# A change to a kernel

A Trainium2 kernel in raw Bass. Each change is traced through the code before it is run; then its result is given, and at the end why.

## The inputs

From the reference program:

~~~python
kernel_name = 'mk_xattn_seq_d2_seqx_r4_8b6be6'
~~~

The reference program's inputs, by name, type and shape:

~~~text
x: float32 [2, 512, 512]
ctx_1024: float32 [2, 1024, 256]
pos_1xS: int32 [1, 512]
mask_BxS_ik0: int32 [2, 512]
L0_xattn_ln_in_w: float32 [512]
L0_xattn_ln_post_attn_w: float32 [512]
L0_xattn_ln_post_cross_w: float32 [512]
L0_xattn_v_qkv: float32 [512, 1536]
L0_xattn_l_qkv: float32 [512, 1536]
L0_xattn_v_dense: float32 [512, 512]
L0_xattn_l_dense: float32 [512, 512]
L0_xattn_cq_w: float32 [512, 256]
L0_xattn_ckv_w: float32 [256, 512]
L0_xattn_cdense_w: float32 [256, 512]
L0_xattn_v_gate: float32 [512, 1376]
L0_xattn_v_up: float32 [512, 1376]
L0_xattn_v_down: float32 [1376, 512]
L0_xattn_l_gate: float32 [512, 1376]
L0_xattn_l_up: float32 [512, 1376]
L0_xattn_l_down: float32 [1376, 512]
L1_xattn_W_mem: float32 [512, 256]
L1_xattn_W_gate: float32 [512, 1024]
L1_xattn_b_gate: float32 [512]
L1_xattn_norm_w: float32 [512]
~~~

## The kernel

This version passes the check below. Parts that the changes do not touch are left out, as marked.

~~~python
import numpy as np
import concourse.bass as bass
from concourse import mybir
from contextlib import ExitStack
F32 = mybir.dt.float32
F32R = mybir.dt.float32r
BF16 = mybir.dt.bfloat16
I32 = mybir.dt.int32
U32 = mybir.dt.uint32
ALU = mybir.AluOpType
ACT = mybir.ActivationFunctionType
AX = mybir.AxisListType.X
P = 128
B, L, H = 2, 512, 512
T = B * L // P
TB = L // P
# ... lines 17 to 22 left out
M = 1024
MT = M // P
# ... lines 25 to 27 left out
PAIRS = NH // 2
UNITS = B * PAIRS
# ... lines 30 to 36 left out
NORMS = ["in", "cross", "mlp"]
TURNS = [(s, t) for s in NORMS for t in range(T)]
turn_no = {k: i for i, k in enumerate(TURNS)}
SMALL = 16 * (3 + B)
EARLY = [("ctxT", 0), ("ctxT", 1), ("masks", 0), ("ctxT", 2), ("ctxT", 3)]
for n_ in range(4):
    EARLY += [("kT", (n_, 0)), ("kT", (n_, 1))]
    EARLY += [("count", 0)] if n_ == 0 else []
    EARLY += [("actT", n_)] if n_ < 3 else []
# ... lines 46 to 55 left out
def self_attention_steps():
    rows_lag, values_lag = 2, 2
    lead = TB + 5
    n = UNITS * TB
    steps = []
    for x in range(lead + n + values_lag + 6):
        todo = []
        def at_end(what, since):
            u, r = divmod(since, TB)
            if since >= 0 and r == TB - 1 and u < UNITS:
                todo.append((what, u, 0))
        y = x - lead
        v = y - values_lag
        if x < n:
            todo.append(("scores", x // TB, x % TB))
        at_end("max_parts", x - 1)
        if 0 <= y < n:
            todo.append(("probs", y // TB, y % TB))
        if 0 <= v < n and v % 2:
            todo += [("values", v // TB, v % TB - 1), ("values", v // TB, v % TB)]
# ... lines 76 to 78 left out
        if v >= 4 and r == TB - 1 and u < UNITS and u % PAIRS == PAIRS - 1:
            todo.append(("context", u // PAIRS, 0))
        steps.append(todo)
    return steps
def cross_attention_steps():
    lead = CSTEPS + 5
    n = UNITS * CSTEPS
    steps = []
    for x in range(n + lead + 4):
        todo = []
        y = x - lead
        def at(what, since, arg=0):
            u, r = divmod(since, CSTEPS)
            if r == 0 and 0 <= u < UNITS:
                todo.append((what, u, arg))
        at("max_parts", x - CSTEPS)
        if x < n:
            todo.append(("scores", x // CSTEPS, x % CSTEPS))
        if 0 <= y < n:
            todo.append(("probs", y // CSTEPS, y % CSTEPS))
        at("max_rows", x - CSTEPS - 1)
        last = UNITS - 1
        if y - 14 < CSTEPS * last:
            at("turn_back", y - 14)
        for c in range(TB):
            at("values", y - 2 * c - 3, c)
        if y == CSTEPS * last + 10:
            todo.append(("turn_back", last, 0))
        if y == CSTEPS * (PAIRS - 1) + 16:
            todo.append(("context", 0, 0))
        if y == CSTEPS * last + 11:
            todo.append(("context", 1, 0))
        steps.append(todo)
    return steps
def xattn_kernel(nc, x, ctx_in, pos, tt, ln_in_w, ln_attn_w, ln_cross_w, v_qkv, l_qkv, v_dense, l_dense,
# ... lines 114 to 122 left out
    def scratch(name, shape, dt=F32):
        return nc.dram_tensor(name, shape, dt, kind="Internal").ap()
# ... lines 125 to 128 left out
    ck_scr = scratch("ck_scr", [NH, 2, CHD, B * M])
    cv_scr = scratch("cv_scr", [B * M, NH * 32], F32)
    ctx = ExitStack()
    with ctx:
# ... lines 133 to 143 left out
        def area(size):
            at = place[0]
            place[0] += size
            return at
        hs = keep("hs", [P, T, H], F32)
        actT_hi_at = place[0]
        actT_hi = keep("actT_hi", [P, KH, B * L], F32R)
# ... lines 151 to 192 left out
        ctxT_hi = sb_at("ctxT_hi", [P, KC, B * M], F32R, area_a)
        ctxT_lo = sb_at("ctxT_lo", [P, KC, B * M], F32R, area_a + 16 * KB)
# ... lines 195 to 218 left out
        cprobs = [sb_at(f"cprobs{i}", [P, n, L], F32, at)
                  for i, (n, at) in enumerate(((8, area_b), (4, actT_hi_at + 8 * KB), (4, actT_lo_at + 8 * KB)))]
# ... lines 221 to 254 left out
        mcT_hi = mem_at("mcT_hi", [P, KC, B * M], F32R)
        mcT_lo = mem_at("mcT_lo", [P, KC, B * M], F32R)
# ... lines 257 to 267 left out
        attn = mem_at("attn", [P, 2, M], F32, mem2)
# ... lines 269 to 276 left out
        banks = [ps("work0", [P, H]), ps("work1", [P, H]), ps("pair0", [P, 2, H]), ps("pair1", [P, 2, H]),
                 ps("acc0", [P, H]), ps("acc1", [P, H])]
        W0, W1, PR0, PR1, A0, A1, H0, H1, H2, H3 = range(10)
        banks += [pair[:, i, :] for pair in banks[PR0:PR1 + 1] for i in range(2)]
        shared = {PR0: (H0, H1), PR1: (H2, H3), H0: (PR0,), H1: (PR0,), H2: (PR1,), H3: (PR1,)}
# ... lines 282 to 285 left out
        filled_as = {}
        def claim(pe, product, place_):
            n = fills[place_]
            fills[place_] += 1
            assert product not in filled_as, product
            filled_as[product] = (place_, n)
            if n:
                pe.wait_ge(bank_freed[place_], n)
            for other in shared.get(place_, ()):
                if fills[other] > other_seen.get((place_, other), 0):
                    other_seen[(place_, other)] = fills[other]
                    pe.wait_ge(bank_freed[other], fills[other])
            return banks[place_]
        def fill_done(mm, product):
            mm.then_inc(bank_filled[filled_as[product][0]], 1)
        def wait_filled(eng, product):
            place_, n = filled_as[product]
            eng.wait_ge(bank_filled[place_], n + 1)
            return banks[place_]
# ... lines 305 to 307 left out
        def free(ins, product):
            ins.then_inc(bank_freed[filled_as[product][0]], 1)
        def wait_emptied(eng, product):
            place_, n = filled_as[product]
            eng.wait_ge(bank_freed[place_], n + 1)
# ... lines 313 to 332 left out
        hi_done = sem("hi_done")
# ... lines 334 to 337 left out
        xs_done = sem("xs_done")
        by_sin_done = sem("by_sin_done")
        rotated = sem("rotated")
# ... lines 341 to 376 left out
        staged = [("kT", n, m) for n in range(B * M // L) for m in range(KC)]
        staged += [("rotT", c, t) for t in range(T) for c in ("k", "q")]
        staged += [("cqT", b, m) for b in range(B) for m in range(KC)]
# ... lines 380 to 382 left out
        FIRST_FREE = UNITS % SLOTS
# ... lines 384 to 386 left out
        for kind, dmas, row_dmas in (("self", 7, 1), ("cross", 9, 2)):
            for u in range(UNITS):
# ... lines 389 to 395 left out
        EXPERT_PLACES = [(A0, A1), (H0, H1)]
        LATE_TURNS = [("in", t) for t in range(3, T)]
# ... lines 398 to 401 left out
        blocks_of = {cut: [q for q, at in enumerate(FF_BLOCKS) if at[0:3] == cut] for cut in FF_CUTS}
        tiles_of = {(e, f, b): [b * TB + i for i in range(TB)] if e == 0 else list(LAST) for e, f, b in FF_CUTS}
        FF_ORDER = []
        for c, cut in enumerate(FF_CUTS):
            for q in blocks_of[cut]:
                FF_ORDER.append(("block", q))
                if c and q == blocks_of[cut][FF_CUTS[c - 1][0]]:
                    FF_ORDER += [("down", (FF_CUTS[c - 1], t)) for t in tiles_of[FF_CUTS[c - 1]]]
            if cut[0] == 1:
                FF_ORDER.append(("others", cut[1]))
# ... lines 412 to 444 left out
        CROSS_ITEMS = ("scores", "max_rows", "probs", "values", "turn_back", "context")
        CQ_PLACES = [(H0, H2), (A1, A0)]
        MIDDLE = []
        for n in range(T):
            todo = [("dense", n, 0), ("dense", n, 1)]
            if 1 <= n < T - 2 or n == T - 1:
                todo.append(("norm", n - 1, 0))
            if n >= 2:
                todo += [("turn", n - 2, 0), ("turn_low", n - 2, 0)]
            todo.append(("squares", n, 0))
# ... lines 455 to 457 left out
            MIDDLE.append(todo)
# ... lines 459 to 468 left out
        def weight_pieces(cut):
# ... lines 470 to 476 left out
            if fw % P:
                ends.append((fw % P, a + fw // P * H, a + (fw // P + 1) * H))
# ... lines 479 to 504 left out
                w = fw % P
                eng.dma_start(ff_raw[s][0:w, a + full * H:a + (full + 1) * H],
                              down_w[e][f0 + full * P:f0 + fw, :]).then_inc(raw_in[s], 16)
# ... lines 508 to 518 stand in the diff
            cross_steps[4 + KH * (m + 1)].insert(0, ("cq_out", (1, m), 0))
        def cross_prob(u, m, h):
            n = (u * CSTEPS + m) * 2 + h
            i, n = divmod(n % 16, 8)
            return cprobs[0][:, n, :] if i == 0 else cprobs[1 + n // 4][:, n % 4, :]
        def three(pe, acc, stat, mov, first, last):
            s_hi, s_lo = stat
            m_hi, m_lo = mov
# ... lines 527 to 532 stand in the diff
            pe.sem_inc(bank_filled[filled_as[product][0]], 1)
        def free_skipped(eng, product):
            eng.sem_inc(bank_freed[filled_as[product][0]], 1)
        def both(hi, lo, *key):
            return hi[key], lo[key]
        block = ctx.enter_context(nc.Block())
        @block.tensor
# ... lines 540 to 547 stand in the diff
            vision = []
            for what, u in EARLY:
                if what == "ctxT":
                    pe.wait_ge(ctx_in_s[u // 2], 16)
                    acc = claim(pe, ("ctxT", u), u % 2)
# ... lines 553 to 557 left out
                elif what == "masks":
                    pe.wait_ge(mask_rows_done, 1)
                    acc = claim(pe, ("masks",), A1)
# ... lines 561 to 563 left out
                elif what == "count":
                    pe.wait_ge(consts_ready, 2)
                    pe.wait_ge(masks_ready, 1)
                    acc = claim(pe, ("vision_count",), H3)
                    fill_done(pe.matmul(acc[0:1, 0:T], minus_half[:, :], is_v[:, :], start=True, stop=True), ("vision_count",))
                elif what == "load":
                    pe.wait_ge(vision_counted, 1)
                    vision.append(load_count(pe, u))
                elif what == "actT":
                    turn_act("in", u)
                elif what == "kT":
# ... lines 575 to 580 left out
                    acc = claim(pe, ("kT", n, m), (A0, A1)[m])
# ... lines 582 to 584 left out
                    fill_done(mm, ("kT", n, m))
                else:
                    acc = claim(pe, ("cv", u), (H0, H1, H2)[u % 3])
                    for v in range(2):
                        for k in range(KC):
                            cols = slice((2 * u + v) * P, (2 * u + v + 1) * P)
                            mm = three(pe, acc[:, v * C:(v + 1) * C], both(ctxT_hi, ctxT_lo, slice(None), k, cols),
                                       both(ckv_hi, ckv_lo, slice(None), k, slice(C, 2 * C)), k == 0, k == KC - 1)
# ... lines 593 to 600 stand in the diff
            def expert_product(product, t, e, n):
                late = product[0] == "dense" and e == 1 and t >= T - 2
                acc = claim(pe, product, (A1, A0)[t % 2] if late else EXPERT_PLACES[e][n % 2])
                cut = product[1] if product[0] == "qkv" else "dense"
                def multiply():
                    for k in range(KH):
                        mm = three(pe, acc[:, :], both(actT_hi, actT_lo, slice(None), k, slice(t * P, (t + 1) * P)),
# ... lines 608 to 614 left out
                        multiply()
                    with pe.Else():
                        fill_skipped(pe, product)
# ... lines 618 to 623 stand in the diff
                    expert_product(("qkv", c, t, e), t, e, n)
                if c != "v" and ROTATED.index((c, t)) >= 2:
                    turn_rotated(*ROTATED[ROTATED.index((c, t)) - 2])
                if c == "k" and 1 <= t < T - 2:
                    turn_act("in", t + 2)
            work = [0]
            def work_bank():
# ... lines 631 to 638 stand in the diff
                            turn_rotated(*ROTATED[u - 2])
                        elif what == "scores":
                            if r == 0:
# ... lines 642 to 644 left out
                            for n in (2 * r, 2 * r + 1):
                                j, i = divmod(n, TB)
                                product = ("self", "S", u, j, i)
                                acc = claim(pe, product, work_bank())
                                width = max(256, (i + 1) * P)
                                mm = pe.matmul(acc[:, 0:width], qs[0:ONES, j, i * P:(i + 1) * P], ks[0:ONES, j, 0:width],
# ... lines 651 to 653 left out
                            turn_rows("self", u, work_bank())
                        elif what == "probs":
                            if r == 0:
# ... lines 657 to 663 stand in the diff
                                mm = pe.matmul(acc[:, first:L], ks[0:ONES + 2, j, r * P:(r + 1) * P],
                                               qs[0:ONES + 2, j, first:L], start=False, stop=True, skip_group_check=True)
                                fill_done(mm, product)
                        elif what == "values":
                            product = ("self", "PV", u)
                            if r == 0:
                                claim(pe, product, A0)
                            acc = banks[A0]
# ... lines 672 to 682 left out
                        elif what == "turn_back":
                            wait_emptied(pe, ("self", "PV", u))
                            product = ("self", "PVT", u)
                            acc = claim(pe, product, work_bank())
# ... lines 687 to 691 left out
            def turn_rows(kind, u, place_):
                pe.wait_ge(parts_done, u + 1 + (0 if kind == "self" else UNITS))
                product = (kind, "max_rows", u)
                acc = claim(pe, product, place_)
# ... lines 696 to 698 left out
            def turn_heads(kind, b, src, nk, next_bank):
                pe.wait_ge(heads_done, (b + 1) * PAIRS + (0 if kind == "self" else UNITS))
                for i in range(TB):
                    product = (kind, "ctxT", b, i)
                    acc = claim(pe, product, next_bank())
# ... lines 704 to 706 left out
            turns = [0]
            def turn_bank():
                turns[0] += 1
                return (W0, W1, A1)[turns[0] % 3]
            def between(what, u, r):
# ... lines 712 to 715 left out
                elif what == "turn":
                    turn_act("cross", u)
                elif what == "cq":
# ... lines 719 to 728 stand in the diff
                        fill_done(mm, product)
                else:
                    return False
                return True
# ... lines 733 to 738 stand in the diff
                        qs, ks, vs = q_stacks["cross"][slot], k_stacks["cross"][slot], v_stacks["cross"][slot]
                        if what == "scores":
                            if r == 0:
# ... lines 742 to 744 left out
                            acc = claim(pe, product, (PR0, PR1)[r % 2])
# ... lines 746 to 749 left out
                        elif what == "probs":
# ... lines 751 to 753 left out
                            for h, g in enumerate(GROUPS):
                                product = ("cross", "T", u, r, h)
                                acc = claim(pe, product, turn_bank())
                                mm = pe.matmul(acc[:, :], ks[g:g + CROWS + 2, j, c * P:(c + 1) * P],
                                               qs[g:g + CROWS + 2, j, :], start=True, stop=True)
                                fill_done(mm, product)
                        elif what == "max_rows":
# ... lines 761 to 767 stand in the diff
                                for h in range(2):
                                    wait_emptied(pe, ("cross", "T", u, 2 * r + j, h))
                            for j in range(2):
# ... lines 771 to 773 left out
                                                   vs[:, block_no * 32:(block_no + 1) * 32],
                                                   cross_prob(u, 2 * r + j, h), start=(r == 0), stop=(r == TB - 1))
                            if r < TB - 1:
                                mm.then_inc(quads_done, 1)
# ... lines 778 to 786 stand in the diff
                            fill_done(mm, product)
                        elif what == "context":
                            turn_heads("cross", u, cheads_out, KC, turn_bank)
# ... lines 790 to 797 left out
            for n in range(T + 3):
                if n < T:
                    wait_emptied(pe, ("cross", "ctxT", n // TB, n % TB))
                    acc = claim(pe, ("cdense", n), (A0, A1)[n % 2])
                    for k in range(KC):
                        mm = three(pe, acc[:, :], both(actT_hi, actT_lo, slice(None), k, slice(n * P, (n + 1) * P)),
                                   both(cd_hi, cd_lo, slice(None), k, slice(None)), k == 0, k == KC - 1)
                    fill_done(mm, ("cdense", n))
                if n >= 3:
                    turn_act("mlp", n - 3)
            def block_product(q):
# ... lines 809 to 811 left out
                if i == 0 and f == 0 and e == 0:
                    for t in range(b * TB, (b + 1) * TB):
                        wait_emptied(pe, ("actT", "mlp", t))
                product = ("block", q)
                acc = claim(pe, product, (PR0, PR1)[q % 2])
                s, w, n = cut_at[(e, f)][0], block_rows(q), (L, 2 * P)[e]
                for g in range(2):
                    dst = acc[0:w, g, 0:n] if e == 0 else acc[0:w, g, 0:n].rearrange("p (b n) -> p b n", b=B)
                    for k in range(KH):
                        c0 = (2 * k + g) * FS[f] + i * P
                        mm = three(pe, dst, both(ff_hi[s], ff_lo[s], slice(None), slice(c0, c0 + w)),
                                   (tokens(actT_hi, e, k, b), tokens(actT_lo, e, k, b)), k == 0, k == KH - 1)
                fill_done(mm, product)
            def down(cut, t):
                e, f, b = cut
                s, a, qs = cut_at[(e, f)][0], KH * 2 * FS[f], blocks_of[cut]
                at = tiles_of[cut].index(t)
                if at == 0:
# ... lines 830 to 832 left out
                acc = claim(pe, product, (A0, A1)[at % 2])
                for i, q in enumerate(qs):
                    w, (hi, lo), cols = block_rows(q), ring_at(q), slice(at * P, (at + 1) * P)
# ... lines 836 to 839 left out
            def others(f):
# ... lines 841 to 844 left out
                for place_ in (W0, W1):
                    pe.wait_ge(bank_freed[place_], fills[place_])
                for pair in OTHERS:
                    for i in range(nb):
# ... lines 849 to 851 left out
                        for g in range(2):
                            dst = banks[W0][0:w, g * 2 * P:(g + 1) * 2 * P].rearrange("p (b n) -> p b n", b=B)
                            for k in range(KH):
                                c0 = (2 * k + g) * FS[f] + i * P
                                mm = three(pe, dst, both(ff_hi[s], ff_lo[s], slice(None), slice(c0, c0 + w)),
                                           (pair_tokens(actT_hi, k, *pair), pair_tokens(actT_lo, k, *pair)), k == 0, k == KH - 1)
# ... lines 858 to 860 left out
                    for at in range(2):
                        if d:
                            pe.wait_ge(others_added, d)
                        cols = slice(at * P, (at + 1) * P)
                        for i in range(nb):
                            w = min(P, FS[f] - i * P)
                            mm = three(pe, banks[W1][:, :], (other_hi[0:w, i, cols], other_lo[0:w, i, cols]),
# ... lines 868 to 881 left out
            for g in range(KC + 2 * KH):
                product = ("wT", g)
                acc = claim(pe, product, g % 2)
# ... lines 885 to 888 left out
            for t in range(T):
                wait_emptied(pe, ("down", 1 if t in LAST else 0, len(FS) - 1, t))
                acc = claim(pe, ("hsT", t), t % 2)
# ... lines 892 to 897 left out
            for m in range(KC):
                acc = claim(pe, ("G", m), (A0, A1)[m])
# ... lines 900 to 903 left out
            for b in range(B):
                for t in range((b + 1) * TB - 2, (b + 1) * TB):
                    wait_emptied(pe, ("hsT", t))
                for m in range(KC):
                    acc = claim(pe, ("qm", b, m), (PR0, PR1)[m])
                    for k in range(KH):
                        mm = three(pe, acc[:, 0, :], both(wm_hi, wm_lo, slice(None), k, slice(m * P, (m + 1) * P)),
                                   both(actT_hi, actT_lo, slice(None), k, slice(b * L, (b + 1) * L)), k == 0, k == KH - 1)
                    fill_done(mm, ("qm", b, m))
            def turn_context(b):
                pe.wait_ge(mc_in, 16 * (b + 1))
                for g in range(TB):
                    product = ("mcT", b, g)
                    acc = claim(pe, product, (W0, W1)[g % 2])
# ... lines 918 to 923 left out
            for n in range(T + 2):
                if n < T:
# ... lines 926 to 931 left out
                    acc = claim(pe, ("ms", n), (PR0, PR1)[n % 2])
                    for h in range(M // L):
                        c0 = b * M + h * L
# ... lines 935 to 938 left out
                if n >= 2:
                    pe.wait_ge(am_done, n - 1)
                    acc = claim(pe, ("amT", n - 2), W0)
# ... lines 942 to 944 left out
                if 1 <= n <= T:
                    t = n - 1
                    pe.wait_ge(exp_done, t + 1)
                    for h in range(2):
                        acc = claim(pe, ("attnT", t, h), (W1, W0)[h])
# ... lines 950 to 953 left out
                if n >= 2:
# ... lines 955 to 959 left out
                    acc = banks[A1]
# ... lines 961 to 964 left out
                    acc = claim(pe, ("mctx", t), W1)
# ... lines 966 to 969 left out
                if 1 <= n <= T:
                    t = n - 1
                    acc = claim(pe, ("gate", t), A1)
                    for k in range(KH):
                        three(pe, acc[:, :], both(actT_hi, actT_lo, slice(None), k, slice(t * P, (t + 1) * P)),
                              both(wgT_hi, wgT_lo, slice(None), k, slice(None)), k == 0, False)
                    pe.wait_ge(mc_ready, t // TB + 1)
                    acc = claim(pe, ("am", t), A0)
# ... lines 978 to 986 left out
        def _(act):
# ... lines 988 to 998 left out
            def squares(stage, t, product):
# ... lines 1000 to 1003 left out
                before = NORMS.index(stage) * T + t
                if before:
                    act.wait_ge(squares_done, before)
                act.activation(square_out[:, :], hs[:, t, :], ACT.Square,
                               accum_out=sum_sq[:, NORMS.index(stage), t:t + 1]).then_inc(squares_done, 1)
            def act_hi(product, t, n=KH):
                hi_part(product, actT_hi[:, 0:n, t * P:(t + 1) * P], lambda a: tiles(a, n))
# ... lines 1011 to 1027 left out
            for what, u in EARLY:
# ... lines 1029 to 1031 left out
                elif what == "actT":
                    act_hi(("actT", "in", u), u)
                    if u < 2:
                        squares("in", u + 2, None)
                elif what == "kT":
                    staged_hi(("kT", *u))
# ... lines 1038 to 1044 left out
            wait_filled(act, ("kT", B * M // L - 1, KC - 1))
# ... lines 1046 to 1050 left out
            def evict(c, t):
# ... lines 1052 to 1058 left out
                else:
                    m = ROTATED.index((c, t))
                    if m >= 2:
                        act.wait_ge(by_sin_done, m - 1)
                        act.wait_ge(rotated, m - 1)
                    dst, src = mixed[:, m % 2, :], acc[:, :]
                free(act.activation(dst, src, ACT.Copy, scale=is_l[:, t:t + 1]), ("qkv", c, t, 0))
            for c, t in SEQ:
# ... lines 1067 to 1072 left out
                if c != "v" and ROTATED.index((c, t)) >= 2:
                    staged_hi(("rotT", *ROTATED[ROTATED.index((c, t)) - 2]))
                if c == "k" and 1 <= t < T - 2:
                    act_hi(("actT", "in", t + 2), t + 2)
# ... lines 1077 to 1081 left out
            def key(v):
                return ("self" if v < UNITS else "cross", v % UNITS)
            def rows_of_maxima(kind, u):
                acc = wait_filled(act, (kind, "max_rows", u))
                v = u + (0 if kind == "self" else UNITS)
                if v == 0:
                    act.wait_ge(rotated, 2 * T)
# ... lines 1089 to 1097 left out
            def take_values(kind, u):
                acc = wait_filled(act, (kind, "PV", u))
                if u >= 2:
                    wait_filled(act, (kind, "PVT", u - 2))
                free(act.activation(pv_out[:, u % 2, :], acc[:, :], ACT.Copy), (kind, "PV", u))
            def attend_self():
                scale = 1.0 / np.sqrt(HD)
                for todo in self_steps:
                    for what, u, r in todo:
                        if what == "rot":
                            staged_hi(("rotT", *ROTATED[u - 2]))
                        elif what == "max_rows":
                            rows_of_maxima("self", u)
                        elif what == "probs":
                            n = u * TB + r
                            if n >= 4:
                                lu, lr = divmod(n - 4, TB)
                                if lr == 3:
                                    wait_filled(act, ("self", "PV", lu))
# ... lines 1117 to 1122 left out
                        elif what == "values" and r == TB - 1:
# ... lines 1124 to 1127 left out
            def between(what, u, r):
                if what == "turn":
                    act_hi(("actT", "cross", u), u)
                elif what == "squares":
                    squares("cross", u, ("dense", u, 1))
                elif what == "cq_out":
                    staged_hi(("cqT", *u))
            def attend_cross():
                scale = 1.0 / np.sqrt(CHD)
                for todo in cross_steps:
                    for what, u, r in todo:
                        between(what, u, r)
                        if what == "max_rows":
                            rows_of_maxima("cross", u)
                            if u == 2:
                                act.wait_ge(small_w_ready, 2)
                                wait_filled(act, ("cqT", B - 1, KC - 1))
                                load_ff(act, 0)
                        elif what == "probs":
# ... lines 1147 to 1149 left out
                            elif u >= 1:
                                wait_filled(act, ("cross", "PV", u - 1))
# ... lines 1152 to 1155 left out
                        elif what == "values" and r == TB - 1:
# ... lines 1157 to 1165 left out
            for n in range(T + 3):
                if n >= 3:
                    act_hi(("actT", "mlp", n - 3), n - 3)
                if n < T:
                    squares("mlp", n, ("cdense", n))
            def next_piece(nxt, i):
                c = ff_cuts.index(nxt)
                if i == 0:
                    act.wait_ge(raw_in[cut_at[nxt][0]], raw_count[nxt])
                    if c == 1:
                        wait_filled(act, ("cross", "PV", UNITS - 1))
# ... lines 1177 to 1183 left out
            def others(f):
# ... lines 1185 to 1187 left out
                for pair in OTHERS:
                    for i in range(nb):
                        w = min(P, FS[f] - i * P)
                        act.wait_ge(others_filled, n + 1)
                        act.activation(other_silu[0:w, :], banks[W0][0:w, 0:2 * P], ACT.Silu).then_inc(others_silu_done, 1)
# ... lines 1193 to 1199 left out
            for what, q in FF_ORDER:
# ... lines 1201 to 1203 left out
                if what != "block":
                    continue
# ... lines 1206 to 1269 left out
        def _(dve):
# ... lines 1271 to 1277 left out
            def lo_part(product, dst, hi, src_of):
                dve.wait_ge(hi_done, hi_no[product])
                acc = banks[filled_as[product][0]]
# ... lines 1281 to 1284 left out
            def act_lo(product, t, n=KH):
                cols = slice(t * P, (t + 1) * P)
                lo_part(product, actT_lo[:, 0:n, cols], actT_hi[:, 0:n, cols], lambda a: tiles(a, n))
            def normed(stage, t):
                no = turn_no[(stage, t)]
                dve.wait_ge(rstd_done, no + 1)
                if no >= 2:
                    wait_filled(dve, ("actT", *TURNS[no - 2]))
                dve.scalar_tensor_tensor(out=xs[:, t % 2, :], in0=hs[:, t, :],
                                         scalar=rstd[:, NORMS.index(stage), t:t + 1], in1=w_row[:, :],
                                         op0=ALU.mult, op1=ALU.mult).then_inc(xs_done, 1)
# ... lines 1296 to 1304 left out
            for what, u in EARLY:
# ... lines 1306 to 1330 left out
                elif what == "load":
                    dve.wait_ge(vision_counted, 1)
                    vision.append(load_count(dve, u))
                elif what == "actT":
                    act_lo(("actT", "in", u), u)
                    if u == 0:
                        normed("in", 2)
                elif what == "kT":
                    staged_lo(("kT", *u))
# ... lines 1340 to 1359 left out
            for c in ("v", "q"):
                at = cut_at[c][0]
                for i, (hi, lo, raw) in enumerate(weight_pieces(c)[0:KH]):
                    dve.wait_ge(high_copied[at], i + 1)
                    dve.tensor_tensor(lo, raw, hi.bitcast(F32), ALU.subtract).then_inc(weights_ready[at], 1)
            for c, t in SEQ:
# ... lines 1366 to 1379 left out
                if c == "v":
                    continue
# ... lines 1382 to 1385 left out
                if m >= 2:
                    wait_filled(dve, ("rotT", *ROTATED[m - 2]))
# ... lines 1388 to 1391 left out
                dve.tensor_tensor(by_cos[:, m % 2, :], by_cos[:, m % 2, :], by_sin[:, m % 2, :], ALU.add).then_inc(rotated, 1)
                if m >= 2:
                    staged_lo(("rotT", *ROTATED[m - 2]))
                if c == "k" and 1 <= t < T - 2:
                    act_lo(("actT", "in", t + 2), t + 2)
            def parts_of_maxima(kind, u):
                v = u + (0 if kind == "self" else UNITS)
                if v >= 2:
                    k2 = "self" if v - 2 < UNITS else "cross"
                    wait_filled(dve, (k2, "max_rows", (v - 2) % UNITS))
# ... lines 1402 to 1404 left out
            def attend_self():
                for todo in self_steps:
                    for what, u, r in todo:
                        if what == "rot":
                            staged_lo(("rotT", *ROTATED[u - 2]))
                        elif what == "scores":
                            for n in (2 * r, 2 * r + 1):
# ... lines 1412 to 1416 left out
                                width = (i + 1) * P
                                free(dve.tensor_tensor_reduce(out=acc[:, 0:width], in0=acc[:, 0:width],
                                                              in1=hide[:, L - width:L], scale=-1.0, scalar=-NEG,
# ... lines 1420 to 1425 left out
                        elif what == "turn_back":
# ... lines 1427 to 1438 left out
                            dve.sem_inc(bank_freed[filled_as[("self", "PVT", u)][0]], 1)
# ... lines 1440 to 1442 left out
            def between(what, u, r):
# ... lines 1444 to 1446 left out
                elif what == "norm":
                    if u == 0:
                        wait_filled(dve, ("self", "PVT", UNITS - 1))
                    normed("cross", u)
                elif what == "turn_low":
                    act_lo(("actT", "cross", u), u)
                elif what == "cq_out":
                    staged_lo(("cqT", *u))
            def attend_cross():
                for todo in cross_steps:
                    for what, u, r in todo:
                        between(what, u, r)
                        if what == "scores":
# ... lines 1460 to 1462 left out
                            if r == 0:
                                dve.wait_ge(parts_done, u + UNITS - 1)
# ... lines 1465 to 1470 left out
                        elif what == "turn_back":
# ... lines 1472 to 1482 left out
                            dve.wait_ge(heads_done, UNITS + u + 1)
                            dve.sem_inc(bank_freed[filled_as[("cross", "PVT", u)][0]], 1)
# ... lines 1485 to 1495 left out
            for n in range(T + 3):
# ... lines 1497 to 1500 left out
                if 1 <= n <= T:
                    if n == 1:
                        wait_filled(dve, ("cross", "PVT", UNITS - 1))
                    normed("mlp", n - 1)
                if n >= 3:
                    act_lo(("actT", "mlp", n - 3), n - 3)
            def others(f):
# ... lines 1508 to 1510 left out
                for pair in OTHERS:
                    for i in range(nb):
# ... lines 1513 to 1516 left out
                        dve.tensor_tensor(other_hid[0:w, :], banks[W0][0:w, 2 * P:4 * P], other_silu[0:w, :], ALU.mult)\
# ... lines 1518 to 1522 left out
                    for t in pair:
                        d += 1
                        dve.wait_ge(others_down, d)
                        dve.scalar_tensor_tensor(out=hs[:, t, :], in0=banks[W1][:, :], scalar=is_v[:, t:t + 1],
                                                 in1=hs[:, t, :], op0=ALU.mult, op1=ALU.add).then_inc(others_added, 1)
                dve.wait_ge(others_added, d)
            for what, q in FF_ORDER:
                if what == "down":
# ... lines 1531 to 1535 left out
                    continue
                if what == "others":
                    with dve.If(vision[T] > 0):
                        others(q)
                    continue
                w, n = block_rows(q), (L, 2 * P)[FF_BLOCKS[q][0]]
                dve.wait_ge(silu_done, q + 1)
                acc = banks[filled_as[("block", q)][0]]
# ... lines 1544 to 1579 left out
            for n in range(T + 3):
# ... lines 1581 to 1616 left out
                if n < T:
                    dve.wait_ge(exp_done, n + 1)
                    dve.sem_inc(bank_freed[filled_as[("ms", n)][0]], 1)
# ... lines 1620 to 1634 left out
        def _(pool):
# ... lines 1636 to 1650 left out
            def take_rest(cut, some=None):
                s = cut_at[cut][0]
                for i, (hi, lo, raw) in enumerate(weight_pieces(cut)):
                    if some is not None and i not in some:
                        continue
                    pool.wait_ge(high_copied[s], copy_before[cut] + i + 1)
                    pool.tensor_tensor(lo, raw, hi.bitcast(F32), ALU.subtract).then_inc(weights_ready[s], 1)
            def norm_scale(stage, t):
                i = NORMS.index(stage)
# ... lines 1660 to 1678 left out
            wait_used(pool, ("kT", B * M // L - 1, KC - 1), ("cv", B * MT // 2 - 1))
# ... lines 1680 to 1685 left out
            for c, t in SEQ:
                if c == "v":
                    continue
# ... lines 1689 to 1696 left out
                if m >= 2:
                    pool.wait_ge(rotated, m - 1)
# ... lines 1699 to 1729 left out
            pool.wait_ge(rotated, 2 * T)
# ... lines 1731 to 1733 left out
            for u in range(SLOTS):
                slot = slot_of[("cross", u)][0]
                wait_filled(pool, ("self", "PV", UNITS - SLOTS + u))
# ... lines 1737 to 1758 left out
        def _(sp):
# ... lines 1760 to 1799 left out
            def load_self(u):
                b, pair, slot = u // PAIRS, u % PAIRS, slot_of[("self", u)][0]
                qs, ks, vs = q_stacks["self"][slot], k_stacks["self"][slot], v_stacks["self"][slot]
                if u >= SLOTS:
                    wait_filled(sp, ("self", "PV", u - SLOTS))
# ... lines 1805 to 1813 left out
            def load_cross_keys(u):
                b, pair, slot = u // PAIRS, u % PAIRS, slot_of[("cross", u)][0]
                ks, vs = k_stacks["cross"][slot], v_stacks["cross"][slot]
                if u < SLOTS:
                    wait_filled(sp, ("self", "PV", UNITS - SLOTS + u))
                    sp.wait_ge(stack_set, SLOTS + 2 * u + 2)
                else:
                    wait_filled(sp, ("cross", "PV", u - SLOTS))
# ... lines 1822 to 1878 left out
            for u in range(UNITS):
# ... lines 1880 to 1888 left out
                if u == UNITS - SLOTS:
                    wait_weights(sp, "dense")
                    sp.dma_start(cq_raw[:, :, :], rows(cq_w)).then_inc(small_w_in, 16)
                    wait_filled(sp, ("actT", "in", T - 1))
# ... lines 1893 to 1907 left out
            for u in range(UNITS):
# ... lines 1909 to 1916 left out
                if u == 2:
                    wait_filled(sp, ("actT", "cross", T - 1))
                    sp.dma_start(w_row[:, :], row_on_all(ln_attn_w)).then_inc(w_row_in, 16)
            wait_filled(sp, ("cross", "PV", UNITS - 1))
# ... lines 1921 to 1927 left out
            wait_filled(sp, ("actT", "mlp", T - 1))
# ... lines 1929 to 1931 left out
            for b in range(B):
# ... lines 1933 to 1935 left out
                sp.dma_start(mc_raw[:, :, :], ctx_d[b * M:(b + 1) * M, :].rearrange("(m p) c -> p m c", p=P)).then_inc(mc_in, 16)
# ... lines 1937 to 1947 left out
def kernel(**inputs):
# ... lines 1949 to 1954 left out
    for name in _INS:
        a = _np.ascontiguousarray(inputs[name])
        arrays[f"in_{name}_dram"] = a
        args.append(nc.dram_tensor(f"in_{name}_dram", a.shape, _mybir.dt.from_np(a.dtype), kind="ExternalInput").ap())
    for i, (shape, dtype) in enumerate(_OUTS):
        dt = _mybir.dt.from_np(_np.dtype(dtype))
        args.append(nc.dram_tensor(f"out_{i}_dram", shape, dt, kind="ExternalOutput").ap())
# ... lines 1962 to 1965 left out
~~~

## The check

Each version is built for the chip and then run in the instruction-level simulator with its race detector on. The run must end, and the outputs must be finite and agree with the reference within bounds. A version can fail by a data race, a semaphore race, a deadlock, NaN or inf, wrong values, a read of memory that it has not written, or a refusal by the build. The simulator fills memory that was never written with NaN and refuses most reads of bytes that still belong to an earlier tile.

## Change 1, to the kernel above

~~~diff
--- before.py
+++ after.py
@@ -508,11 +508,22 @@
         self_steps = self_attention_steps()
         for i, at in enumerate((2, 3)):
             self_steps[at].append(("rot", i, 0))
+        self_steps[1].append(("busy", 3, 0))
+        self_steps[2].insert(1, ("busy", 3, 0))
+        self_steps[3].insert(0, ("busy", 3, 0))
+        self_steps[3].append(("busy", 6, 0))
+        self_steps[8].append(("busy", 2, 0))
         cross_steps = cross_attention_steps()
         cross_steps[0] += [("norm", T - 1, 0)]
         cross_steps[1] += [("turn", T - 2, 0)]
         cross_steps[2] += [("turn_low", T - 2, 0), ("turn", T - 1, 0)]
         cross_steps[3] += [("turn_low", T - 1, 0)]
+        cross_steps[0].insert(0, ("busy", "turns", (0, 3)))
+        cross_steps[1].insert(-1, ("busy", "turns", (1, 2)))
+        cross_steps[2].append(("busy", "queries", 3))
+        cross_steps[3].append(("busy", "queries", 2))
+        for at in range(14, 17):
+            cross_steps[at].insert(1, ("busy", "values", 2))
         for m in range(KC):
             for i in range(KH):
                 cross_steps[4 + KH * m + i].append(("cq", (1, m), i))
@@ -527,6 +538,9 @@
             pe.matmul(acc, s_hi, m_hi, start=first, stop=False)
             pe.matmul(acc, s_hi, m_lo, start=False, stop=False)
             return pe.matmul(acc, s_lo, m_hi, start=False, stop=last)
+        def keep_busy(pe, acc, n, width=L):
+            for _ in range(n):
+                pe.matmul(acc[:, 0:width], actT_hi[:, 0, 0:P], actT_hi[:, 0, 0:width], start=True, stop=True)
         def load_count(eng, t):
             return eng.value_load(vision_count[0:1, t:t + 1], min_val=0, max_val=B * L)
         def fill_skipped(pe, product):
@@ -540,8 +554,13 @@
         def _(pe):
             pe.wait_ge(consts_ready, 1)
             def turn_act(stage, t):
-                pe.wait_ge(xs_done, turn_no[(stage, t)] + 1)
-                acc = claim(pe, ("actT", stage, t), (H2, H3)[t % 2] if (stage, t) in LATE_TURNS else t % 2)
+                if stage == "mlp" and t >= T - 3:
+                    acc = claim(pe, ("actT", stage, t), t % 2)
+                    keep_busy(pe, acc[:, :], 4)
+                    pe.wait_ge(xs_done, turn_no[(stage, t)] + 1)
+                else:
+                    pe.wait_ge(xs_done, turn_no[(stage, t)] + 1)
+                    acc = claim(pe, ("actT", stage, t), (H2, H3)[t % 2] if (stage, t) in LATE_TURNS else t % 2)
                 for k in range(KH):
                     mm = pe.transpose(acc[:, k * P:(k + 1) * P], xs[:, t % 2, k * P:(k + 1) * P], ident[:, :])
                 fill_done(mm, ("actT", stage, t))
@@ -593,8 +612,13 @@
                     fill_done(mm, ("cv", u))
             def turn_rotated(c, t):
                 m = ROTATED.index((c, t))
-                pe.wait_ge(rotated, m + 1)
-                acc = claim(pe, ("rotT", c, t), (W0, W1)[m % 2])
+                if m == 0:
+                    acc = claim(pe, ("rotT", c, t), (W0, W1)[m % 2])
+                    keep_busy(pe, acc, 8, 3 * P)
+                    pe.wait_ge(rotated, m + 1)
+                else:
+                    pe.wait_ge(rotated, m + 1)
+                    acc = claim(pe, ("rotT", c, t), (W0, W1)[m % 2])
                 for k in range(KH):
                     mm = pe.transpose(acc[:, k * P:(k + 1) * P], by_cos[:, m % 2, k * P:(k + 1) * P], ident[:, :])
                 fill_done(mm, ("rotT", c, t))
@@ -618,6 +642,10 @@
             for n, (c, t) in enumerate(SEQ):
                 if c == "k":
                     wait_emptied(pe, ("actT", "in", t))
+                if (c, t) == ("q", 0):
+                    wait_emptied(pe, ("kT", B * M // L - 1, 1))
+                    wait_emptied(pe, ("actT", "in", 2))
+                    keep_busy(pe, banks[A1], 36, 3 * P)
                 if t == 0:
                     wait_weights(pe, c, KH)
                 for e in range(2):
@@ -631,8 +659,12 @@
                 work[0] += 1
                 return (W0, W1, A1, H0)[work[0] % 4]
             def attend_self():
+                claim(pe, ("self", "T", 0, 0, 1), H2)
                 for todo in self_steps:
                     for what, u, r in todo:
+                        if what == "busy":
+                            keep_busy(pe, banks[H2][:, :], u)
+                            continue
                         slot, use = slot_of[("self", u)]
                         qs, ks, vs = q_stacks["self"][slot], k_stacks["self"][slot], v_stacks["self"][slot]
                         if what == "rot":
@@ -657,7 +689,8 @@
                                 pe.wait_ge(rows_in[slot], rows_full[("self", u)])
                             for j in range(2):
                                 product = ("self", "T", u, r, j)
-                                acc = claim(pe, product, (H1, H2, H3)[(2 * (u * TB + r) + j) % 3])
+                                place_ = (H1, H2, H3)[(2 * (u * TB + r) + j) % 3]
+                                acc = banks[place_] if product in filled_as else claim(pe, product, place_)
                                 first = min(r * P, L - 256)
                                 pe.matmul(acc[:, r * P:(r + 1) * P], ident_bf[:, :], hide_t[:, :],
                                           start=True, stop=False, skip_group_check=True)
@@ -719,10 +752,13 @@
                     b, m = u
                     product = ("cqT", b, m)
                     if r == 0:
+                        if product not in filled_as:
+                            claim(pe, product, CQ_PLACES[b][m])
+                        if m == 0:
+                            keep_busy(pe, banks[CQ_PLACES[b][m]], (14, 6)[b], (2 * P, L)[b])
                         pe.wait_ge(small_w_ready, 1)
                         for t in range((b + 1) * TB - 2, (b + 1) * TB):
                             wait_emptied(pe, ("actT", "cross", t))
-                        claim(pe, product, CQ_PLACES[b][m])
                     mm = three(pe, banks[CQ_PLACES[b][m]][:, :], both(cq_hi, cq_lo, slice(None), r, slice(m * P, (m + 1) * P)),
                                both(actT_hi, actT_lo, slice(None), r, slice(b * L, (b + 1) * L)), r == 0, r == KH - 1)
                     if r == KH - 1:
@@ -733,6 +769,19 @@
             def attend_cross():
                 for todo in cross_steps:
                     for what, u, r in todo:
+                        if what == "busy":
+                            if u == "turns":
+                                wait_emptied(pe, ("actT", "cross", T - 4 + r[0]))
+                                keep_busy(pe, banks[(W0, W1)[r[0]]][:, :], r[1])
+                            elif u == "queries":
+                                if ("cqT", 1, 0) not in filled_as:
+                                    claim(pe, ("cqT", 1, 0), CQ_PLACES[1][0])
+                                keep_busy(pe, banks[CQ_PLACES[1][0]][:, :], r)
+                            else:
+                                if ("cross", "PV", 0) not in filled_as:
+                                    claim(pe, ("cross", "PV", 0), A0)
+                                keep_busy(pe, banks[A0][:, :], r)
+                            continue
                         if between(what, u, r) or what not in CROSS_ITEMS:
                             continue
                         slot, use = slot_of[("cross", u)]
@@ -761,7 +810,7 @@
                             turn_rows("cross", u, turn_bank())
                         elif what == "values":
                             product = ("cross", "PV", u)
-                            if r == 0:
+                            if r == 0 and product not in filled_as:
                                 claim(pe, product, A0)
                             acc = banks[A0]
                             for j in range(2):
@@ -778,9 +827,11 @@
                             else:
                                 fill_done(mm, product)
                         elif what == "turn_back":
-                            wait_emptied(pe, ("cross", "PV", u))
                             product = ("cross", "PVT", u)
                             acc = claim(pe, product, turn_bank())
+                            if u == UNITS - 1:
+                                keep_busy(pe, acc[:, :], 4)
+                            wait_emptied(pe, ("cross", "PV", u))
                             for i in range(TB):
                                 mm = pe.matmul(acc[:, i * 64:(i + 1) * 64], pv_out[:, u % 2, i * P:(i + 1) * P],
                                                add_halves[:, :, :].rearrange("p j d -> p (j d)"), start=True, stop=True)
~~~

### Trace

1. The hunks, in order.
   - Step lists: "busy" entries go into `self_steps` 1, 2, 3, 8 and `cross_steps` 0 to 3 and 14 to 16.
   - `keep_busy`: n matmuls with `actT_hi[:, 0, 0:P]` stationary and `actT_hi[:, 0, 0:width]` moving, into a given bank.
   - `turn_act`: for mlp t >= 5 the claim precedes the `xs_done` wait, with 4 dummies between.
   - `turn_rotated`: for m == 0 the claim of W0 comes first, then 8 dummies of width 384.
   - SEQ loop: at ("q", 0), two waits, then 36 dummies into A1.
   - `attend_self`: H2 is claimed early for ("self","T",0,0,1); busy entries write H2; the later claim becomes conditional.
   - "cq": the claim moves before the waits, with dummies in H0 (width 256) or A1 (width 512).
   - `attend_cross`: busy entries write W0, W1, A1, A0; PV 0 may be claimed early.
   - "turn_back": the claim moves before `wait_emptied`, with 4 dummies for the last unit.

2. Operand legality. T = 2*512/128 = 8. Stationary is [128,128], moving at most [128,512], both F32R in SBUF as in `three`. Output is at most 512 fp32 columns, one 2 KiB bank. `banks[H2]` is `pair1[:, 0, :]`, one bank of the pair. With `start=True` each dummy overwrites. The next real product in each bank is a transpose or a group whose first matmul has start set (`k == 0`, `r == 0`, or `start=True` on the mask matmul and on the "turn_back" matmuls). The Trainium skill's PSUM page says the first matmul clears the bits over the bank and overwrites, so dummy sums do not leak. The TensorE page says matmuls complete in program order, so these same-bank writes land in order.

3. ("q", 0). Does width 384 read unwritten tiles? It reads tokens 0 to 383, tiles 0 to 2. `wait_emptied(pe, ("actT", "in", 2))` follows DVE's `lo_part`, which itself does `dve.wait_ge(hi_done, hi_no[product])`. The hi count is ordered, so tiles 0, 1 and 2 are written. Tile 3 is outside the read.

4. Is A1 free there? No claim precedes the 36 dummies. The last early user of A1 is kT (3,1), and `wait_emptied(pe, ("kT", B * M // L - 1, 1))` covers it. The e = 0 SEQ products use `EXPERT_PLACES[0][n % 2]`, so A1 would be busy only if an odd n came before ("q", 0). `staged` runs t-major with k before q, so ("k", 0) comes before ("q", 0). With k at n = 0 in A0 and q at n = 1, A1 is untouched until q claims it. The definition of SEQ is left out. A v tile between the two would break this, but nothing printed puts one there. The explicit kT wait would be redundant in that case.

5. `turn_rotated`, m = 0. The call comes at index 2 of ROTATED, ("k", 1), after the waits of step 3, so tiles 0 to 2 are ready for 384 columns. Can the early claim deadlock? W0's earlier users are ctxT and actT products drained in the early loop. PE issues no signal between the two swapped waits that another engine needs. The swap is harmless.

6. Self busy entries. lead = 4 + 5 = 9, so the first "probs" is at step 9 and the last busy at step 8. Between them `work_bank` gives W0, W1, A1, H0 and rotT uses W0 or W1, so H2 stays with its early claim. The original place for u=0, r=0, j=1 is index 1 % 3, which is H2, the same bank. `acc = banks[place_] if product in filled_as` avoids the assert and a second count. One claim gives one `fill_done`. The early claim waits for the late turn t = 6, which ACT and DVE empty inside the SEQ loop.

7. Self reads of `actT_hi` at width 512. Tiles 0 to 3 were needed by the SEQ products, whose `wait_emptied` at each k tile PE already passed. The next ACT write there is the self context, whose product PE fills well after step 8, so a fill wait orders it. Address aliases in the left-out allocation lines cannot be checked. The printed alias `actT_hi_at + 8 * KB` starts at k = 2, while the dummies touch k = 0 only.

8. Do other engines trip over "busy"? ACT and DVE loops dispatch on `what` by equality, and the printed branches contain no catch-all. PE does `continue` before `slot_of[...]`, so the string u is never looked up. `insert(-1)` on `cross_steps[1]` lands before ("turn", 6).

9. "turns" entries. MIDDLE issues turns 0 to 5. At step 0 the wait is for cross 4 emptied, then W0 is written; at step 1 for cross 5, then W1. Turn 6 claims W0 later in step 1, and turn 7 claims W1 in step 2. Could the wait deadlock? DVE's `turn_low` 4 and 5 belong to MIDDLE, before any cross score. Cross 4 emptied also implies hi tiles 0 to 3 are written, enough for width 512.

10. "queries" and cq. At step 2, after turn 7 is issued, A1 is claimed for cqT (1,0). Dense finished in MIDDLE and norm 7 already depends on it, so its release cannot depend on this claim. Until cq (1,0) ends at step 7, scores use PR0/PR1 and turns W0/W1. `turn_bank` first runs for `max_rows` at step 9. Step 3 reuses the claim, and cq r = 0 at step 4 sees it in `filled_as`.

11. cq (0,0) runs before its own wait on tiles 2 and 3. Does it race with ACT? Its width is 2*P, tiles 0 and 1. Turns 2 and 3 are already claimed, or `wait_emptied` would have no entry, and their claims on W0 and W1 waited for turns 0 and 1 to be freed. The read is ordered. For b = 1 the width 512 reads tiles 0 to 3 while only 4 to 7 may be in flight.

12. "values" entries. The `values` indexing gives 8 steps per unit, so lead = 13 and the first values item is at y = 3, step 16. The claim of A0 at step 14 follows cqT (1,1), which ends at step 11 and is staged by cq_out at step 12. `insert(1)` puts the step 16 dummies before values r = 0. `if r == 0 and product not in filled_as` keeps the count right. No other claim takes A0 between. cprobs sit at 8 KiB or above, clear of k = 0.

13. "turn_back". Swapping two waits with nothing between is neutral. For the last unit the dummies read tiles 0 to 3, which ACT rewrote for context b = 0. Is that ordered? Context 0 comes much earlier in the step list, and its products sat in W0, W1, A1. PE has reclaimed each bank many times since, the first claim after each context product waiting for DVE's release after hi. Context 1, which writes tiles 4 to 7, is issued one step later. This closes.

14. mlp turns 5 to 7. The claim for t = 5 waits for mlp 3 to be freed, and the earlier claim for t = 4 waited for mlp 2. Tiles 0 to 3 are written before the 512-wide read. Later writes go to tiles 4 and up. The swapped `xs_done` wait depends on DVE's norm, whose wait is on turn t-2's fill, already issued.

15. No fault is found in the printed lines. Claims stay one per fill, every dummy read is limited to finished tiles, and every bank is either claimed or known emptied. The riskiest new access is the unclaimed write of A1 at ("q", 0), closed by the kT (3,1) wait given q at n = 1; the residual doubt is the unprinted SEQ order and memory aliases. The forecast is a pass.

Verdict before the run: it passes the check (chance of passing: 84 in 100).

### Result

The version passed the check. It also gave the right result on a Trainium2 chip.

## Why change 1 passed

A near version failed with a data race:

~~~text
RaceCondition: Single-core race (core 0)
READ(actT_hi_50) without proper synchronization with prior op WRITE(actT_hi_50) which is Activation instruction #293, but this READ is only synchronized with Activation instructions through #292.
Prior Instruction I-8830 : ACT Activation wait:S[bank_filled0]>=58 out=[dt.float32r@actT_hi_50_set+256:[[4096, 128], [1024, 4], [1, 128]]] in=[dt.float32@work0_set:[[512, 128], [1, 512]], 0, 1, 0] func=ActivationFunctionType.Copy  update:S[hi_done]++1
[cut]
~~~

From that version to this one:

~~~diff
--- before.py
+++ after.py
@@ -756,5 +756,5 @@
                             claim(pe, product, CQ_PLACES[b][m])
                         if m == 0:
-                            keep_busy(pe, banks[CQ_PLACES[b][m]][:, :], (7, 6)[b])
+                            keep_busy(pe, banks[CQ_PLACES[b][m]], (14, 6)[b], (2 * P, L)[b])
                         pe.wait_ge(small_w_ready, 1)
                         for t in range((b + 1) * TB - 2, (b + 1) * TB):
~~~

The easiest break is the dummy run ahead of cq (0, 0). The "cq" branch calls `keep_busy` before its own `wait_emptied(pe, ("actT", "cross", t))` for t = 2 and 3, so tiles 2 and 3 of `actT_hi` may still be being written by ACT. The argument `(2 * P, L)[b]` keeps the b = 0 read to `actT_hi[:, 0, 0:256]`, tiles 0 and 1. Those are ordered: turns 2 and 3 are already claimed, in W0 and W1, and each claim waited on `bank_freed` for the turn before it in that bank. DVE gives that release only after `dve.wait_ge(hi_done, hi_no[product])`.

The near version omitted the width, so `keep_busy` used its default L = 512. The message names a Copy from `work0_set` into `actT_hi_50_set+256`, 128 columns for each of 4 k. That is tile 2, the even turn in W0. The READ was synchronized only through ACT #292, and this write is #293. The message as printed names no PE instruction, but only this line differs between the failing and the passing version, so the reader is the dummy matmul.

For b = 1 the 512 columns are tiles 0 to 3, finished by then, while later turns write tiles 4 to 7. The deciding rule is the race detector's: a read needs a wait that covers the earlier write. It comes from the message; the widths and waits come from the code.

The trace in hindsight. The forecast was right. Step 11 decided it: width `2*P`, tiles 0 and 1, ordered by the claims of turns 2 and 3. It named the very read that failed at width 512. Step 4 rested on the left-out definition of SEQ, inferring that q comes at n = 1. Step 5 rested on the same ordering, and steps 10 and 12 on CSTEPS = 8, also unprinted. Step 7 left other memory aliases open. The pass shows that none of these produced a race or wrong values in this version; it does not print the SEQ order. Step 15 ranked the A1 write as riskiest, while the near run shows the cq width as the tight spot.

To carry over. When filler matmuls are moved ahead of a product's waits, check the exact columns they read against what earlier bank claims already order, for each value of b. A result that is thrown away still has to be read from finished bytes.
